# A change to a kernel

A Trainium2 kernel in raw Bass. Each change is traced through the code before it is run; then its result is given, and at the end why.

## The inputs

From the reference program:

~~~python
kernel_name = 'mk_vit_tower_cls_d1_tok_img256_r4_bac19c'
~~~

The reference program's inputs, by name, type and shape:

~~~text
x: float32 [8, 64, 128, 64]
cls_tok: float32 [1, 1, 64]
L0_tok_W: float32 [64, 1152]
L0_attn_WQ: float32 [64, 64]
L0_attn_WK: float32 [64, 64]
L0_attn_WV: float32 [64, 64]
L0_ffn_Wr: float32 [64, 8]
L0_ffn_br: float32 [8]
L0_ffn_W1: float32 [8, 64, 64]
L0_ffn_b1: float32 [8, 64]
L0_ffn_g1: float32 [8, 64]
L0_ffn_be1: float32 [8, 64]
L0_ffn_m1: float32 [8, 64]
L0_ffn_v1: float32 [8, 64]
L0_ffn_W2: float32 [8, 64, 64]
L0_ffn_b2: float32 [8, 64]
L0_ffn_g2: float32 [8, 64]
L0_ffn_be2: float32 [8, 64]
L0_ffn_m2: float32 [8, 64]
L0_ffn_v2: float32 [8, 64]
L0_ffn_Wo: float32 [8, 64, 64]
L0_ffn_bo: float32 [8, 64]
~~~

## The kernel

This version passes the check below. Parts that the changes do not touch are left out, as marked.

~~~python
from contextlib import ExitStack
import numpy as np
import concourse.bass as bass
from concourse import mybir
F32 = mybir.dt.float32
F32R = mybir.dt.float32r
ALU = mybir.AluOpType
ACT = mybir.ActivationFunctionType
AX = mybir.AxisListType.X
NB, C, T, V = 8, 64, 128, 64
D = 64
NTOK = 16
PATCH = 16
STEP = 8
S = V * NTOK
NT = S // 128
NF = PATCH // 2 + 1
NRI = 2 * NF
EVEN, ODD = (NF + 1) // 2, NF // 2
NEXP, NPAIR = 8, 4
CH = 512
QG = 4
SCALE = 1.0 / np.sqrt(D)
EPS_SUM = 1e-9
EPS_LN = 1e-5
EPS_BN = 1e-3
def dft_table():
# ... lines 28 to 35 left out
    out = np.zeros((128, 5, NRI))
    for half in range(2):
        for r in range(4):
            out[64 * half:64 * half + 64, r] = flat[4 * half + r]
    pad = flat[STEP:].sum(0)
    pad[2 * EVEN:] *= -1
    out[64:, 4] = pad
    return out.reshape(128, 5 * NRI).astype(np.float32)
def tower(nc, x, cls_tok, tok_W, WQ, WK, WV, Wr, br, W1, b1, g1, be1, m1, v1,
          W2, b2, g2, be2, m2, v2, Wo, bo, ident_in, dft_in, out):
    ctx = ExitStack()
    def sb(name, shape, dt=F32):
        return ctx.enter_context(nc.sbuf_tensor(name, shape, dt))
    def pb(name, shape, dt=F32):
        return ctx.enter_context(nc.psum_tensor(name, shape, dt))
    def sem(name):
        return ctx.enter_context(nc.semaphore(name))
    with ctx:
        XW = sb("XW", [128, NPAIR * (S + 128)])
        X1 = sb("X1", [128, 4096])
        X = [x_[:, 0:4096].rearrange("p (j r v) -> p j r v", j=16, r=4) for x_ in (XW, X1)]
        WB = XW[:, 0:4096].rearrange("p (e s) -> p e s", e=NEXP)
        Z = sb("Z", [128, S])
        Zv = Z[:, 0:CH].rearrange("p (v n) -> p v n", n=NTOK)
        H = sb("H", [128, NB, NT * D])
        xc = sb("xc", [128, NT, D])
        sq = sb("sq", [128, NT, D])
        e32 = [sb(f"e32_{i}", [128, NT, D]) for i in range(2)]
        prod = sb("prod", [128, NT, 2, D])
        xc2 = sb("xc2", [128, NT, D])
        e232 = sb("e232", [128, NT, D])
        facc = sb("facc", [128, 1, CH])
        eT = [sb(f"eT{i}", [128, CH]) for i in range(2)]
        G = [sb(f"G{i}", [128, S]) for i in range(2)]
        EP = sb("EP", [128, 3, S])
        PT = [sb(f"PT{g}", [128, 4 * (g + 1), CH]) for g in range(2)]
        UT = sb("UT", [128, CH])
        half_m = UT
        pv = sb("pv", [128, QG, D])
        ot = sb("ot", [128, QG, D])
        E2T = sb("E2T", [128, NB, CH])
        h1 = [h_.rearrange("p (c a s) -> p c a s", c=2, a=NPAIR)
              for h_ in (sb("h1", [128, 2 * NPAIR * CH])[:, :], X1[:, :])]
        t2b = sb("t2b", [128, NPAIR, CH])
        ident = sb("ident", [128, 128])
        dft = sb("dft", [128, 5, NRI])
        Wef = sb("Wef", [128, 5, 2, D])
        A32 = sb("A32", [128, 2, D])
        AT32 = sb("AT32", [64, D])
        qkv = sb("qkv", [64, 3, D])
        WVT = sb("WVT", [128, D])
        e0B = sb("e0B", [128, D])
        c0B = sb("c0B", [128, D])
        c1B = sb("c1B", [128, D])
        e0T = sb("e0T", [64, 128])
        ag = sb("ag", [128, 2, D])
        agT = sb("agT", [128, 4])
        v0B = sb("v0B", [128, D])
        w00 = sb("w00", [128, 1])
        W1f = sb("W1f", [128, NEXP * D])
        W2f = sb("W2f", [128, NPAIR, D])
        Wof = sb("Wof", [128, NEXP, D])
# ... lines 98 to 131 left out
        Hs = H[:, 2:8, :].rearrange("p b n -> p (b n)")
        dgs, s2B = Hs[:, 0:CH], Hs[:, CH:CH + NPAIR * D]
        EPs = EP[:, :, :].rearrange("p a n -> p (a n)")
        Wraw = EPs[0:64, 768:768 + NRI * C].rearrange("p (g c) -> p g c", c=C)
# ... lines 136 to 145 left out
        t2 = [[PT[1][:, e, :] for e in range(NEXP)],
              [(EPs[:, CH * e:CH * e + CH] if e < 4 else t2b[:, e - 4, :]) for e in range(NEXP)]]
        yT = [UT, Z[:, 0:CH]]
        Sp = [pb(f"Sp{i}", [128, 2 * CH]) for i in range(2)]
        PTp = [pb(f"PTp{i}", [128, CH]) for i in range(2)]
        MM = pb("MM", [128, 2 * CH])
        M0, M1 = MM[:, 0:CH], MM[:, CH:2 * CH]
        L1p = [[Sp[i][:, CH * c:CH * c + CH] for c in range(2)] for i in range(2)]
        L2p = [PTp[0], PTp[1]]
        ld_first, ld_w, ld_ffn, ld_bn, st_cls = (
# ... lines 156 to 161 left out
        n1_sum, n1_mean, n1_cent, n1_sq, n1_ss, n1_var, n1_rstd = (
            sem(n) for n in "n1_sum n1_mean n1_cent n1_sq n1_ss n1_var n1_rstd".split())
        e_done, sr_ready, sr_done, r0_done = (
            sem(n) for n in "e_done sr_ready sr_done r0_done".split())
        et_ready, et_done, g_ready, g0_done, g1_done = (
            sem(n) for n in "et_ready et_done g_ready g0_done g1_done".split())
        s_ready, max_done, negm_done, exp_done, tri_done, p_done, pt_ready, pt_done = (
            sem(n) for n in "s_ready max_done negm_done exp_done tri_done p_done pt_ready pt_done".split())
        u_ready, u_done, o_ready, p0_arg, p0_exp, p0_done, tot_done, rinv_done = (
            sem(n) for n in "u_ready u_done o_ready p0_arg p0_exp p0_done tot_done rinv_done".split())
        a0_done, ot_done, pv_done, pvs_done, h2_done = (
            sem(n) for n in "a0_done ot_done pv_done pvs_done h2_done".split())
        n2_sum, n2_mean, n2_cent, n2_sq, n2_ss, n2_var, n2_rstd = (
            sem(n) for n in "n2_sum n2_mean n2_cent n2_sq n2_ss n2_var n2_rstd".split())
        e2_done, facc_done, e2t_ready, e2t_done = (
            sem(n) for n in "e2_done facc_done e2t_ready e2t_done".split())
        passed_pool, passed_dve = (
            sem(n) for n in "passed_pool passed_dve".split())
        l1_ready, h1_done, l2_ready, t_done = (
            sem(n) for n in "l1_ready h1_done l2_ready t_done".split())
        l3_ready, y_done, tr_ready, oa_done, o_done, hw_done = (
            sem(n) for n in "l3_ready y_done tr_ready oa_done o_done hw_done".split())
        st_half = [sem(f"st_half{c}") for c in range(2)]
        once = {
            "pool_steps": """const_set const_set const_set const_set ag_z wr_z c_var c_rstd bn_var bn_m bn_rstd bn_scale bn_ms bn_shift
                bn_c2z bn_diag bn_w2
                k_h1 k_h2 k_var k_rstd""".split(),
            "act_steps": """a_copied a_copied a_copied a_copied bn_Tc c_sq c_e0Tc c_vecc c_vecc c_ag c_ag
                bn_row bn_neg bn_neg bn_c2 bn_c2
                k_exp k_sq k_eTc q_cmc q_exp q_bcc q_bcc q_bcc q_bcc q_wTc q_wTc
                c_h1 c_h1 c_h1 c_h1 c_y""".split(),
            "dve_steps": """c_sum c_mean c_cent wef_done wef_done c_ss c_e0 c_w00p c_w00
                k_max k_max2 k_neg k_p0 k_tot k_rc k_a0 k_sum k_mean k_cent k_ss k_e2
                bn_bo q_lga q_lgb q_mx q_sub q_sum q_rc q_w q_gx q_gx q_gx q_gx q_wbc c_t""".split(),
            "pe_steps": """wraw_T wraw_T wraw_T bn_T a_ready c_e0T c_vec bn_rows k_r0T k_eT q_lf q_lg
                q_bc q_bc q_bc q_bc q_wT q_wb c_l1 c_l2 c_l3 c_tr""".split(),
        }
        pool_steps, act_steps, dve_steps, pe_steps = (sem(engine) for engine in once)
        def nth(step, n):
            engine, = (steps for steps in once.values() if step in steps)
            return [0, *(place + 1 for place, name in enumerate(engine) if name == step)][max(n, 0)]
        def up_to_last(batches):
            return min(batches, NB) if isinstance(batches, int) else batches
        def at(value):
            return max(value, 0) if isinstance(value, int) else value
        def bc(ap, n):
            return ap.unsqueeze(2).to_broadcast([ap.shape[0], ap.shape[1], n])
        def bct(ap, n):
            return ap.unsqueeze(1).to_broadcast([ap.shape[0], n, ap.shape[1]])
        def Hb(b, t0=0, n=NT):
            return H[:, bass.ds(b, 1), t0 * D:(t0 + n) * D].rearrange("p a (t d) -> p (a t) d", d=D)
        def chunks(t):
            if t < QG:
                return [(t, 0, t + 1)]
            return [(QG + 2 * (t - QG), 0, QG), (QG + 2 * (t - QG) + 1, QG, t - QG + 1)]
        NCH = 12
        def place(t):
            return 2 * (t % QG) + t // QG
        block = ctx.enter_context(nc.Block())
        @block.sync
        def _(sp):
# ... lines 223 to 230 left out
            def load_x(b, q):
                sp.wait_ge(y_ready, at(b - 1))
                for half in range(2):
                    src = x[bass.ds(b, 1), :, :, :].rearrange("a c (j h r) v -> (a c) j h (r v)", h=2, r=4)
                    sp.dma_start(X[q][64 * half:64 * half + 64, :, :, :].rearrange("p j r v -> p j (r v)"),
                                 src[:, :, half, :]).then_inc(ld_x[q], 16)
            load_x(0, 0)
            load_x(1, 1)
            for half in range(2):
                sp.dma_start(W1f[64 * half:64 * half + 64, :].rearrange("p (e h) -> p e h", e=NEXP),
                               W1.rearrange("e d h -> d e h")).then_inc(ld_ffn, 16)
            for half in range(2):
                sp.dma_start(W2f[64 * half:64 * half + 64, :, :],
                               W2.rearrange("(a s) h k -> s h a k", s=2)[half, :, :, :]).then_inc(ld_ffn, 16)
            for half in range(2):
                sp.dma_start(Wof[64 * half:64 * half + 64, :, :], Wo.rearrange("e h k -> h e k")).then_inc(ld_ffn, 16)
            sp.wait_ge(pool_steps, nth("wr_z", 1))
            for c in range(2):
                sp.dma_start(WrB[64 * c:64 * c + 64, NEXP * c:NEXP * c + NEXP], Wr).then_inc(ld_ffn, 16)
            sp.dma_start(bo_s[:, :], bo).then_inc(ld_ffn, 16)
            sp.dma_start(brB[:, :], br.rearrange("(a e) -> a e", a=1).to_broadcast([128, NEXP])).then_inc(ld_ffn, 16)
            with sp.Fori(1, NB // 2) as j:
                load_x(2 * j, 0)
                load_x(2 * j + 1, 1)
            def store(k, b, c):
                sp.wait_ge(o_done, at(k + 2))
                dst = out[bass.ds(b, 1), 1 + CH * c:1 + CH * (c + 1), :].rearrange("a (t p) d -> p (a t) d", p=128)
                sp.dma_start(dst, O32[c][:, :, :]).then_inc(st_half[c], 16)
            sp.wait_ge(o_done, 1)
            sp.dma_start(out[:, 0, :], Oc[:, :]).then_inc(st_cls, 16)
            with sp.Fori(0, NB) as b:
                store(2 * b, b, 0)
                store(2 * b + 1, b, 1)
            sp.wait_ge(st_half[0], at(16 * NB))
            sp.wait_ge(st_half[1], at(16 * NB))
            sp.wait_ge(st_cls, 16)
        @block.gpsimd
        def _(pool):
            pool.memset(half_m[:, :], -0.5).then_inc(pool_steps, 1)
            pool.memset(onesf[:, :], 1.0).then_inc(pool_steps, 1)
            pool.memset(cst[:, :], 1.0 / NB).then_inc(pool_steps, 1)
            pool.wait_ge(pool_steps, nth("const_set", 3))
            pool.memset(cst[:, 8:16], -0.5).then_inc(pool_steps, 1)
            pool.memset(agT[:, :], 0.0).then_inc(pool_steps, 1)
            pool.memset(WrB[:, :], 0.0).then_inc(pool_steps, 1)
            pool.memset(facc[:, :, :], 0.0).then_inc(facc_done, 1)
            pool.wait_ge(ld_first, 48)
            pool.wait_ge(wt_copied, 3)
            for r in range(5):
                pool.wait_ge(odd_sum, at(r))
                pool.tensor_tensor(prO, WTo, bct(dft[:, r, 2 * EVEN:NRI], D), ALU.mult).then_inc(odd_mul, 1)
            pool.wait_ge(dve_steps, nth("c_ss", 1))
            pool.tensor_scalar(st[:, 2, 0:1], st[:, 1, 0:1], 1.0 / D, EPS_LN, ALU.mult, ALU.add).then_inc(pool_steps, 1)
            pool.wait_ge(pool_steps, nth("c_var", 1))
            pool.wait_ge(pool_steps, nth("const_set", 1))
            pool.tensor_tensor(st[:, 3, 0:1], st[:, 2, 0:1], half_m[:, 0:1], ALU.pow).then_inc(pool_steps, 1)
            pool.wait_ge(act_steps, nth("bn_Tc", 1))
            pool.tensor_scalar(bn[:, 1, :, :], bn[:, 1, :, :], 1.0, EPS_BN, ALU.mult, ALU.add).then_inc(pool_steps, 1)
            pool.tensor_tensor(bn[:, 2, :, :], bn[:, 2, :, :], bn[:, 3, :, :], ALU.subtract).then_inc(pool_steps, 1)
            pool.wait_ge(pool_steps, nth("bn_var", 1))
            pool.tensor_tensor(bn[:, 1, :, :], bn[:, 1, :, :], half_m[:, 0:2 * NPAIR].rearrange("p (l a) -> p l a", l=2),
                               ALU.pow).then_inc(pool_steps, 1)
            pool.wait_ge(pool_steps, nth("bn_rstd", 1))
            pool.tensor_tensor(bn_s[:, :, :], bn[:, 1, :, :], bn[:, 0, :, :], ALU.mult).then_inc(pool_steps, 1)
            pool.wait_ge(pool_steps, nth("bn_scale", 1))
            pool.tensor_tensor(bn[:, 2, :, :], bn[:, 2, :, :], bn_s[:, :, :], ALU.mult).then_inc(pool_steps, 1)
            pool.wait_ge(pool_steps, nth("bn_ms", 1))
            pool.tensor_tensor(bn_c[:, :, :], bn[:, 2, :, :], bn[:, 4, :, :], ALU.add).then_inc(pool_steps, 1)
            pool.wait_ge(pool_steps, nth("bn_shift", 1))
            pool.memset(c2sel[:, :], 0.0).then_inc(pool_steps, 1)
            pool.wait_ge(pool_steps, nth("bn_c2z", 1))
            pool.tensor_tensor(dgs.rearrange("p (a n) -> p a n", a=NPAIR), bct(ident[:, :], NPAIR), bc(bn_s[:, 1, :], 128),
                               ALU.mult).then_inc(pool_steps, 1)
            def ln1_rstd(b):
                pool.wait_ge(n1_ss, at(b + 1))
                pool.sem_inc(passed_pool)
                pool.tensor_scalar(st[:, 2, :], st[:, 1, :], 1.0 / D, EPS_LN, ALU.mult, ALU.add).then_inc(n1_var, 1)
                pool.wait_ge(n1_var, at(b + 1))
                pool.sem_inc(passed_pool)
                pool.tensor_tensor(st[:, 3, :], st[:, 2, :], cst[:, 8:8 + NT], ALU.pow).then_inc(n1_rstd, 1)
            def tri(b, t):
                pool.wait_ge(exp_done, at(8 * b + t + 1))
                pool.sem_inc(passed_pool)
                blk_ = EP[:, t % 2, 128 * t:128 * t + 128]
                pool.affine_select(out=blk_, in_=blk_, compare_op=ALU.is_ge, fill=0.0, base=0,
                                   pattern=[[-1, 128]], channel_multiplier=1).then_inc(tri_done, 1)
# ... lines 317 to 329 left out
            def ln2_rstd(b):
                pool.wait_ge(n2_ss, at(b + 1))
                pool.sem_inc(passed_pool)
                pool.tensor_scalar(st2[:, 2, :], st2[:, 1, :], 1.0 / D, EPS_LN, ALU.mult, ALU.add).then_inc(n2_var, 1)
                pool.wait_ge(n2_var, at(b + 1))
                pool.sem_inc(passed_pool)
                pool.tensor_tensor(st2[:, 3, :], st2[:, 2, :], cst[:, 8:8 + NT], ALU.pow).then_inc(n2_rstd, 1)
            def feat_sum(b):
                pool.wait_ge(e2t_done, at(b + 1))
                pool.sem_inc(passed_pool)
                pool.wait_ge(facc_done, at(b + 1))
                pool.sem_inc(passed_pool)
                pool.tensor_tensor(facc[:, :, :], facc[:, :, :], E2T[:, bass.ds(b, 1), :], ALU.add).then_inc(facc_done, 1)
            pool.wait_ge(ld_ffn, 16 * 10)
            pool.wait_ge(act_steps, nth("bn_row", 1))
            pool.tensor_tensor(W2f[:, :, :], W2f[:, :, :], s2B.rearrange("p (a n) -> p a n", a=NPAIR),
                               ALU.mult).then_inc(pool_steps, 1)
            pool.wait_ge(pool_steps, nth("const_set", 4))
            ln1_rstd(0)
            tri(0, 0)
# ... lines 350 to 369 left out
            def class_h():
                pool.wait_ge(dve_steps, nth("k_a0", 1))
                pool.tensor_tensor(ccx[:, :], v0B[0:8, :], clsS[:, 6:7].to_broadcast([8, D]), ALU.mult).then_inc(pool_steps, 1)
                pool.wait_ge(pool_steps, nth("k_h1", 1))
                pool.tensor_tensor(h2c[:, :], ccx[:, :], c0B[0:8, :], ALU.add).then_inc(pool_steps, 1)
            def class_rstd():
                pool.wait_ge(dve_steps, nth("k_ss", 1))
                pool.tensor_scalar(clsS[:, 10:11], clsS[:, 9:10], 1.0 / D, EPS_LN, ALU.mult, ALU.add).then_inc(pool_steps, 1)
                pool.wait_ge(pool_steps, nth("k_var", 1))
                pool.tensor_tensor(clsS[:, 11:12], clsS[:, 10:11], cst[0:8, 8:9], ALU.pow).then_inc(pool_steps, 1)
# ... lines 380 to 387 left out
            def resid(b, c):
                hb = Hb(b, QG * c, QG)
                pool.tensor_tensor(hb, hb, wob[:, QG * c:QG * c + QG, :], ALU.add).then_inc(hw_done, 1)
# ... lines 391 to 396 left out
        def _(act):
            def copy(dst, src):
                return act.activation(dst, src, ACT.Copy)
            for n in range(3):
                act.wait_ge(pe_steps, nth("wraw_T", n + 1))
                if n < 2:
                    src = Sp[n][:, 0:CH] if n == 0 else Sp[1][:, 0:CH]
                if n == 0:
                    copy(WTe[:, :, 0:5], Sp[0][:, 0:5 * D].rearrange("p (g d) -> p d g", d=D)).then_inc(wt_copied, 1)
                elif n == 1:
                    copy(WTe[:, :, 5:10], Sp[0][:, CH:CH + 5 * D].rearrange("p (g d) -> p d g", d=D)).then_inc(wt_copied, 1)
                else:
                    copy(WTo, Sp[1][:, 0:8 * D].rearrange("p (g d) -> p d g", d=D)).then_inc(wt_copied, 1)
            act.wait_ge(pe_steps, nth("a_ready", 1))
            for i in range(2):
                copy(A32[:, i, :], M1[:, 0:D]).then_inc(act_steps, 1)
            copy(AT32[:, :], M1[0:64, D:2 * D]).then_inc(act_steps, 1)
            copy(WVT[:, :], M1[:, 2 * D:3 * D]).then_inc(act_steps, 1)
            copy(bn[:, :, :, :], M1[:, 320:360].rearrange("p (n l a) -> p n l a", n=5, l=2)).then_inc(act_steps, 1)
            act.wait_ge(dve_steps, nth("c_cent", 1))
            act.activation(e0B[:, :], c1B[:, :], ACT.Square).then_inc(act_steps, 1)
            act.wait_ge(pe_steps, nth("c_e0T", 1))
            copy(e0T[:, :], M1[0:64, 3 * D:3 * D + 128]).then_inc(act_steps, 1)
            act.wait_ge(pe_steps, nth("c_vec", 1))
            copy(ag[:, :, :], M1[:, 0:2 * D].rearrange("p (a d) -> p a d", a=2)).then_inc(act_steps, 1)
            copy(v0B[:, :], M1[:, 2 * D:3 * D]).then_inc(act_steps, 1)
            act.wait_ge(pool_steps, nth("ag_z", 1))
            for c in range(2):
                copy(agT[64 * c:64 * c + 64, 2 * c:2 * c + 2], M1[64 * c:64 * c + 64, 384:386]).then_inc(act_steps, 1)
            def z_copy(b):
                act.wait_ge(y_ready, at(b + 1))
                act.wait_ge(zt_ready, at(b))
                copy(Zv, M0[:, :].rearrange("p (n v) -> p v n", n=NTOK)).then_inc(z_done, 1)
            def h_copy(b):
                act.wait_ge(zt_ready, at(b + 1))
                copy(Hb(b).rearrange("p (c i) d -> p c i d", c=2), M0[:, :].rearrange("p (i c d) -> p c i d", c=2, d=D))\
                    .then_inc(h_done, 1)
            def ln1_sq(b, q):
                act.wait_ge(n1_cent, at(b + 1))
                act.activation(sq[:, :, :], xc[:, :, :], ACT.Square).then_inc(n1_sq, 1)
            def et_copy(b, q):
                act.wait_ge(et_ready, at(b + 1))
                copy(eT[q][:, :], M1[:, :]).then_inc(et_done, 1)
            def sr_copy(b, q):
                act.wait_ge(sr_ready, at(b + 1))
                act.wait_ge(a0_done, at(2 * (b - 1)))
                copy(sr[q][:, :, :], PTp[1][:, 384:384 + 2 * NT].rearrange("p (t s) -> p t s", s=2)).then_inc(sr_done, 1)
            def g_copy(b, q):
                act.wait_ge(g_ready, at(b + 1))
                copy(G[q][:, CH:S], PTp[0][:, :]).then_inc(g1_done, 1)
                copy(G[q][:, 0:CH], M1[:, :]).then_inc(g0_done, 1)
            def expo(b, q, t):
                act.wait_ge(negm_done, at(8 * b + t + 1))
                act.wait_ge(p_done, at(8 * b + t - 1))
                n = 128 * (t + 1)
                act.activation(EP[:, t % 2, 0:n], Sp[t % 2][:, 0:n], ACT.Exp, bias=negm[q][:, t:t + 1],
                               scale=SCALE).then_inc(exp_done, 1)
            def pt_copy(b, t):
                for i, k0, n in chunks(t):
                    act.wait_ge(pt_ready, at(NCH * b + i + 1))
                    g, tq = t // QG, t % QG
                    if tq == 0:
                        act.wait_ge(u_ready, at(2 * (b - 1) + g + 1))
                    copy(PT[g][:, k0:k0 + n, 128 * tq:128 * tq + 128],
                         PTp[i % 2][:, 0:128 * n].rearrange("p (k q) -> p k q", q=128)).then_inc(pt_done, 1)
            def u_copy(b, g):
                act.wait_ge(u_ready, at(2 * b + g + 1))
                act.wait_ge(o_ready, at(2 * b + g))
                copy(UT[:, :], M1[:, :]).then_inc(u_done, 1)
            def class_exp(b, g):
                act.wait_ge(p0_arg, at(2 * b + g + 1))
                act.activation(pz[:, 1, :], pz[:, 0, :], ACT.Exp).then_inc(p0_exp, 1)
            def ln2_sq(b):
                act.wait_ge(n2_cent, at(b + 1))
                act.wait_ge(e2t_ready, at(b))
                act.activation(e232[:, :, :], xc2[:, :, :], ACT.Square).then_inc(n2_sq, 1)
            def e2t_copy(b):
                act.wait_ge(e2t_ready, at(b + 1))
                copy(E2T[:, bass.ds(b, 1), :], M1[:, :].unsqueeze(1)).then_inc(e2t_done, 1)
            z_copy(0)
            h_copy(0)
            ln1_sq(0, 0)
            act.wait_ge(pe_steps, nth("bn_rows", 1))
            copy(s2B, PTp[0][:, 0:NPAIR * D]).then_inc(act_steps, 1)
            act.wait_ge(pool_steps, nth("bn_c2z", 1))
            for s, c2 in enumerate((PTp[0][:, 256:260], PTp[1][:, 256:260])):
                act.activation(negc2[:, s:NEXP:2], c2, ACT.Copy, scale=-1.0).then_inc(act_steps, 1)
            for s, c2 in enumerate((PTp[0][0:64, 256:260], PTp[1][0:64, 256:260])):
                copy(c2sel[:, (NEXP + 1) * s::2 * (NEXP + 1)], c2).then_inc(act_steps, 1)
            et_copy(0, 0)
            g_copy(0, 0)
            sr_copy(0, 0)
            z_copy(1)
            expo(0, 0, 0)
            h_copy(1)
            def body(b, q, first=False, last=False, y_next=True):
                for t in range(NT):
                    if t > 0:
                        pt_copy(b, t - 1)
                    elif not first:
                        pt_copy(b - 1, NT - 1)
                    if t == 5 and not last:
                        sr_copy(b + 1, 1 - q)
                    if t == 3 and not last:
                        et_copy(b + 1, 1 - q)
                    if t == 4 and not last:
                        g_copy(b + 1, 1 - q)
                    if t == 7 and y_next:
                        z_copy(b + 2)
                    if t < NT - 1:
                        expo(b, q, t + 1)
                    elif not last:
                        expo(b + 1, 1 - q, 0)
                    if t == 7 and y_next:
                        h_copy(b + 2)
                    if t == 0 and not last:
                        ln1_sq(b + 1, 1 - q)
                    if not first:
# ... lines 515 to 517 left out
                        if t == 4:
                            ln2_sq(b - 1)
                        if t == 7 and last:
                            act.wait_ge(dve_steps, nth("k_cent", 1))
                            act.activation(e2c[:, :], ccx[:, :], ACT.Square).then_inc(act_steps, 1)
                        if t == 7:
                            e2t_copy(b - 1)
                    if t == 5:
                        class_exp(b, 0)
                        u_copy(b, 0)
                    if t == 3 and last:
                        act.wait_ge(dve_steps, nth("k_neg", 1))
                        act.activation(clsS[:, 3:4], clsS[:, 2:3], ACT.Exp).then_inc(act_steps, 1)
            def h1_pair(b, p):
                for c in range(2):
                    act.wait_ge(l1_ready, at(8 * b + 2 * p + c + 1))
                    act.wait_ge(l2_ready, at(8 * (b - 1) + 2 * p - 6))
                    act.activation(h1[b % 2][:, c, p, :], L1p[p % 2][c], ACT.Relu, bias=c1[:, p:p + 1],
                                   scale=s1[:, p:p + 1]).then_inc(h1_done, 1)
# ... lines 537 to 553 left out
            act.wait_ge(dve_steps, nth("bn_bo", 1))
            copy(e2cT[:, :], M0[0:64, 128:136]).then_inc(act_steps, 1)
            copy(f64[:, :], M0[0:64, 144:272]).then_inc(act_steps, 1)
            h1_pair(1, 1)
            h1_pair(1, 2)
# ... lines 559 to 566 left out
            act.wait_ge(pe_steps, nth("q_wT", 1))
            copy(wT[:, 0:S], MM[0:8, :]).then_inc(act_steps, 1)
            copy(wT[:, S:S + 128], Sp[0][0:8, 0:128]).then_inc(act_steps, 1)
            def y_copy(b, c):
                act.wait_ge(l3_ready, at(4 * b + 4))
                act.wait_ge(tr_ready, at(2 * b + c - 1))
                copy(yT[c][:, :], (M0, M1)[c][:, :]).then_inc(y_done, 1)
            act.wait_ge(pe_steps, nth("c_l1", 1))
            for p in range(NPAIR):
# ... lines 576 to 579 left out
            act.wait_ge(pe_steps, nth("c_l3", 1))
            copy(yTc[:, :], M1[0:64, 320:328]).then_inc(act_steps, 1)
            h1_pair(2, 2)
            h1_pair(2, 3)
# ... lines 584 to 595 left out
        def _(dve):
# ... lines 597 to 616 left out
            dve.reduce_sum(st[:, 1, 0:1], e0B[:, :], AX).then_inc(dve_steps, 1)
            dve.wait_ge(pool_steps, nth("c_rstd", 1))
            dve.tensor_scalar(e0B[:, :], c1B[:, :], st[:, 3, 0:1], None, ALU.mult).then_inc(dve_steps, 1)
            dve.wait_ge(act_steps, nth("c_vecc", 2))
# ... lines 621 to 624 left out
            def ln1_centre(b):
                dve.wait_ge(h_done, at(b + 1))
                dve.sem_inc(passed_dve)
                dve.reduce_sum(st[:, 0, :], Hb(b), AX).then_inc(n1_sum, 1)
                dve.wait_ge(n1_sum, at(b + 1))
                dve.tensor_scalar(st[:, 0, :], st[:, 0, :], -1.0 / D, None, ALU.mult).then_inc(n1_mean, 1)
                dve.wait_ge(n1_mean, at(b + 1))
                dve.tensor_tensor(xc[:, :, :], Hb(b), bc(st[:, 0, :], D), ALU.add).then_inc(n1_cent, 1)
            def ln1_ss(b, q):
                dve.wait_ge(n1_sq, at(b + 1))
                dve.reduce_sum(st[:, 1, :], sq[:, :, :], AX).then_inc(n1_ss, 1)
            def ln1_e(b, q):
                dve.wait_ge(n1_rstd, at(b + 1))
                dve.wait_ge(u_ready, at(2 * (b - 1)))
                dve.tensor_tensor(e32[q][:, :, :].rearrange("p (i c) d -> p c i d", c=2),
                                  xc[:, :, :].rearrange("p (c i) d -> p c i d", c=2),
                                  st[:, 3, :].rearrange("p (c i) -> p c i", c=2).unsqueeze(3).to_broadcast([128, 2, QG, D]),
                                  ALU.mult).then_inc(e_done, 1)
            def ln1_sr(b, q):
                dve.wait_ge(sr_done, at(b + 1))
                dve.reduce_max(r0max[:, bass.ds(b, 1)], sr[q][:, :, 1], AX).then_inc(r0_done, 1)
            def smax(b, q, t):
                dve.wait_ge(s_ready, at(8 * b + t + 1))
                dve.reduce_max(rmax[:, t:t + 1], Sp[t % 2][:, :], AX).then_inc(max_done, 1)
                dve.wait_ge(max_done, at(8 * b + t + 1))
                dve.tensor_scalar(negm[q][:, t:t + 1], rmax[:, t:t + 1], sr[q][:, place(t), 0:1], -SCALE,
                                  ALU.max, ALU.mult).then_inc(negm_done, 1)
            def mask(b, q, t):
                dve.wait_ge(tri_done, at(8 * b + t + 1))
                dve.wait_ge(pt_ready, at(NCH * b + (chunks(t)[0][0])))
                n = 128 * (t + 1)
                dve.scalar_tensor_tensor(out=EP[:, 2, 0:n], in0=Sp[t % 2][:, 0:n], scalar=0.0, in1=EP[:, t % 2, 0:n],
                                         op0=ALU.not_equal, op1=ALU.mult,
                                         accum_out=rsum[q][:, t:t + 1]).then_inc(p_done, 1)
            def class_arg(b, q, g):
                ts = slice(QG * g, QG * g + QG)
                dve.wait_ge(pv_done, at(2 * b + g))
                dve.scalar_tensor_tensor(out=pz[:, 0, :], in0=sr[q][:, g:NT:2, 0], scalar=SCALE, in1=negm[q][:, ts],
                                         op0=ALU.mult, op1=ALU.add).then_inc(p0_arg, 1)
# ... lines 664 to 676 left out
            def o_norm(b, g):
                dve.wait_ge(o_ready, at(2 * b + g + 1))
                dve.wait_ge(h2_done, at(2 * b + g))
                dve.tensor_tensor(ot[:, :, :], M1[:, 0:QG * D].rearrange("p (t d) -> p t d", d=D), bc(pz[:, 3, :], D),
                                  ALU.mult).then_inc(ot_done, 1)
            def ln2_centre(b):
                dve.wait_ge(h2_done, at(2 * b + 2))
                dve.sem_inc(passed_dve)
                dve.reduce_sum(st2[:, 0, :], Hb(b), AX).then_inc(n2_sum, 1)
                dve.wait_ge(n2_sum, at(b + 1))
                dve.tensor_scalar(st2[:, 0, :], st2[:, 0, :], -1.0 / D, None, ALU.mult).then_inc(n2_mean, 1)
                dve.wait_ge(n2_mean, at(b + 1))
                dve.tensor_tensor(xc2[:, :, :], Hb(b), bc(st2[:, 0, :], D), ALU.add).then_inc(n2_cent, 1)
            def ln2_ss(b):
                dve.wait_ge(n2_sq, at(b + 1))
                dve.reduce_sum(st2[:, 1, :], e232[:, :, :], AX).then_inc(n2_ss, 1)
            def ln2_e(b):
                dve.wait_ge(n2_rstd, at(b + 1))
                dve.tensor_tensor(e2tok, xc2[:, :, :].rearrange("p (c i) d -> p c i d", c=2),
                                  st2[:, 3, :].rearrange("p (c i) -> p c i", c=2).unsqueeze(3).to_broadcast([128, 2, QG, D]),
                                  ALU.mult).then_inc(e2_done, 1)
# ... lines 698 to 702 left out
            def class_max():
                dve.wait_ge(pe_steps, nth("k_r0T", 1))
                dve.reduce_max(clsS[:, 0:1], M0[0:8, 0:128], AX).then_inc(dve_steps, 1)
                dve.wait_ge(dve_steps, nth("k_max", 1))
                dve.tensor_scalar(clsS[:, 1:2], clsS[:, 0:1], w00[0:8, 0:1], -SCALE, ALU.max, ALU.mult).then_inc(dve_steps, 1)
                dve.wait_ge(dve_steps, nth("k_max2", 1))
                dve.scalar_tensor_tensor(out=clsS[:, 2:3], in0=w00[0:8, 0:1], scalar=SCALE, in1=clsS[:, 1:2],
                                         op0=ALU.mult, op1=ALU.add).then_inc(dve_steps, 1)
            def class_weight():
                dve.wait_ge(act_steps, nth("k_exp", 1))
                dve.scalar_tensor_tensor(out=clsS[:, 4:5], in0=w00[0:8, 0:1], scalar=0.0, in1=clsS[:, 3:4],
                                         op0=ALU.not_equal, op1=ALU.mult).then_inc(dve_steps, 1)
                dve.wait_ge(dve_steps, nth("k_p0", 1))
                dve.tensor_scalar(clsS[:, 5:6], clsS[:, 4:5], EPS_SUM, None, ALU.add).then_inc(dve_steps, 1)
                dve.wait_ge(dve_steps, nth("k_tot", 1))
                dve.reciprocal(clsS[:, 5:6], clsS[:, 5:6]).then_inc(dve_steps, 1)
                dve.wait_ge(dve_steps, nth("k_rc", 1))
                dve.tensor_tensor(clsS[:, 6:7], clsS[:, 4:5], clsS[:, 5:6], ALU.mult).then_inc(dve_steps, 1)
            def class_centre():
                dve.wait_ge(pool_steps, nth("k_h2", 1))
                dve.reduce_sum(clsS[:, 7:8], h2c[:, :], AX).then_inc(dve_steps, 1)
                dve.wait_ge(dve_steps, nth("k_sum", 1))
                dve.tensor_scalar(clsS[:, 8:9], clsS[:, 7:8], -1.0 / D, None, ALU.mult).then_inc(dve_steps, 1)
                dve.wait_ge(dve_steps, nth("k_mean", 1))
                dve.tensor_scalar(ccx[:, :], h2c[:, :], clsS[:, 8:9], None, ALU.add).then_inc(dve_steps, 1)
            def class_ss():
                dve.wait_ge(act_steps, nth("k_sq", 1))
                dve.reduce_sum(clsS[:, 9:10], e2c[:, :], AX).then_inc(dve_steps, 1)
# ... lines 731 to 808 left out
            def spread(i):
                for s in range(2):
                    w_ = gw9[:, 0:NT, 2 * i + s].rearrange("p (j c) -> p j c", c=2).unsqueeze(3).to_broadcast([128, QG, 2, D])
                    ins = dve.tensor_copy(gx[i % 2][:, QG * s:QG * s + QG, :].rearrange("p j (c d) -> p j c d", c=2), w_)
                ins.then_inc(dve_steps, 1)
            def gated(b, p):
                for s in range(2):
                    e = 2 * p + s
                    dve.wait_ge(l2_ready, at(8 * b + e + 1))
                    dve.wait_ge(l3_ready, at(4 * (b - 1) + p - 3))
                    dve.scalar_tensor_tensor(out=t2[b % 2][e], in0=L2p[s][:, :], scalar=negc2[:, e:e + 1], in1=WB[:, e, :],
                                             op0=ALU.max, op1=ALU.mult).then_inc(t_done, 1)
            def out_add(b, c):
                dve.wait_ge(tr_ready, at(2 * b + c + 1))
                dve.wait_ge(hw_done, at(2 * b + c + 2))
                dve.wait_ge(st_half[c], at(16 * b))
                y = (M0, M1)[c][:, :].rearrange("p (t s d) -> p t s d", s=2, d=D)
                dve.tensor_tensor(O32[c][:, :, :], y[:, :, 0, :], Hb(b, QG * c, QG), ALU.add).then_inc(oa_done, 1)
                dve.wait_ge(oa_done, at(2 * b + c + 1))
                dve.tensor_tensor(O32[c][:, :, :], y[:, :, 1, :], O32[c][:, :, :], ALU.add).then_inc(o_done, 1)
# ... lines 829 to 863 left out
        def _(pe):
            ON = dict(start=True, stop=True)
# ... lines 866 to 881 left out
            def y_piece(b, q, n):
# ... lines 883 to 885 left out
                for c in range(2):
                    vs = slice(32 * c, 32 * c + 32)
                    if n < 4:
                        pe.matmul(M0[64 * c:64 * c + 64, :], Wef[:, n, 0, :], X[q][:, :, n, vs],
                                  start=(n == 0), stop=False, skip_group_check=True)
                    else:
                        pe.matmul(M0[64 * c:64 * c + 64, 0:CH - 32], Wef[:, n - 4, 1, :], X[q][:, 1:16, n - 4, vs],
                                  start=False, stop=False, skip_group_check=True)
                if n == 7:
                    for c in range(2):
                        ins = pe.matmul(M0[64 * c:64 * c + 64, CH - 32:CH], Wef[:, 4, 1, :], X[q][:, 15, 3, 32 * c:32 * c + 32],
                                        start=False, stop=True, skip_group_check=True)
                    ins.then_inc(y_ready, 1)
            def z_turn(b):
                pe.wait_ge(z_done, at(b + 1))
                for i in range(QG):
                    ins = pe.transpose(M0[:, 128 * i:128 * i + 128], Z[:, 128 * i:128 * i + 128], ident[:, :])
                ins.then_inc(zt_ready, 1)
            def e_turn(b, q):
                pe.wait_ge(e_done, at(b + 1))
                pe.wait_ge(ot_done, at(2 * (b - 1)))
                for i in range(QG):
                    ins = pe.transpose(M1[:, 128 * i:128 * i + 128], e32[q][:, 2 * i:2 * i + 2, :], ident[:, :])
                ins.then_inc(et_ready, 1)
            def g_pair(b, q):
                pe.wait_ge(et_done, at(b + 1))
                pe.wait_ge(pt_done, at(NCH * (b - 1) + 3))
                for c in range(2):
                    rows = slice(64 * c, 64 * c + 64)
                    ins = pe.matmul((M1, PTp[0])[c][:, :], A32[rows, :, :], eT[q][rows, :], **ON)
                ins.then_inc(g_ready, 1)
            def sr_turn(b, q):
                pe.wait_ge(pt_done, at(NCH * (b - 1) + 4))
                for i in range(QG):
                    ins = pe.matmul(PTp[1][:, 384 + 4 * i:388 + 4 * i], eT[q][:, 128 * i:128 * i + 128], agT[:, :], **ON)
                ins.then_inc(sr_ready, 1)
            def score(b, q, t):
                if t < QG:
                    pe.wait_ge(g0_done, at(b + 1))
                else:
                    pe.wait_ge(g1_done, at(b + 1))
                pe.wait_ge(p_done, at(8 * b + t - 1))
                for c in range(2):
                    rows = slice(64 * c, 64 * c + 64)
                    ins = pe.matmul(Sp[t % 2][:, CH * c:CH * c + CH], G[q][rows, 128 * t:128 * t + 128], eT[q][rows, :], **ON)
                ins.then_inc(s_ready, 1)
            def p_turn(b, t):
                for i, k0, n in chunks(t):
                    pe.wait_ge(p_done, at(8 * b + t + 1))
                    pe.wait_ge(pt_done, at(NCH * b + i - 1))
                    if i == 1:
                        pe.wait_ge(sr_done, 1)
                    if i == 7:
                        pe.wait_ge(sr_done, up_to_last(b + 2))
                    if i == QG:
                        pe.wait_ge(g1_done, up_to_last(b + 2))
                    for k in range(n):
                        ins = pe.transpose(PTp[i % 2][:, 128 * k:128 * k + 128],
                                           EP[:, 2, 128 * (k0 + k):128 * (k0 + k) + 128], ident[:, :])
                    ins.then_inc(pt_ready, 1)
            def u_group(b, q, g):
                pe.wait_ge(pt_done, at(NCH * b + (NCH if g else QG)))
                pe.wait_ge(ot_done, at(2 * b + g))
                if g == 0:
                    pe.wait_ge(g0_done, up_to_last(b + 2))
                else:
                    pe.wait_ge(e2t_done, at(b))
                nk = QG * (g + 1)
                for k in range(nk):
                    q0 = 128 * max(0, k - QG * g)
                    half = slice(D * (k % 2), D * (k % 2) + D)
                    ins = pe.matmul(M1[half, q0:CH], e32[q][:, place(k), :], PT[g][:, k, q0:CH],
                                    start=(k < 2), stop=(k >= nk - 2), skip_group_check=True)
                ins.then_inc(u_ready, 1)
            def o_group(b, g):
                pe.wait_ge(u_done, at(2 * b + g + 1))
                for i in range(QG):
                    rows = slice(0, D if g == 0 and i == 0 else 128)
                    ins = pe.matmul(M1[:, D * i:D * i + D], UT[rows, 128 * i:128 * i + 128], WVT[rows, :], **ON)
                ins.then_inc(o_ready, 1)
            def e2_turn(b):
                pe.wait_ge(e2_done, at(b + 1))
                for i in range(QG):
                    ins = pe.transpose(M1[:, 128 * i:128 * i + 128], e232[:, 2 * i:2 * i + 2, :], ident[:, :])
                ins.then_inc(e2t_ready, 1)
            pe.wait_ge(dve_steps, nth("wef_done", 2))
            for n in range(4):
                y_piece(0, 0, n)
            pe.wait_ge(dve_steps, nth("c_e0", 1))
            pe.wait_ge(act_steps, nth("bn_Tc", 1))
            pe.transpose(M1[0:64, 3 * D:3 * D + 128], e0B[:, :], ident[:, :]).then_inc(pe_steps, 1)
            pe.wait_ge(act_steps, nth("c_e0Tc", 1))
            pe.matmul(M1[:, 0:D], e0T[:, :], AT32[:, :], **ON)
            pe.matmul(M1[:, D:2 * D], e0T[:, :], A32[0:64, 0, :], **ON)
            for c in range(2):
                pe.matmul(M1[64 * c:64 * c + 64, 384:385], AT32[:, :], e0T[:, 0:1], **ON)
            pe.matmul(M1[:, 385:386], A32[0:64, :, :], e0T[:, 0:1], **ON)
            pe.matmul(M1[:, 2 * D:3 * D], e0T[:, :], WVT[0:64, :], **ON).then_inc(pe_steps, 1)
            for n in range(4, 8):
                y_piece(0, 0, n)
            z_turn(0)
            pe.wait_ge(pool_steps, nth("bn_diag", 1))
            for s in range(2):
                pe.matmul(PTp[0][64 * s:64 * s + 64, 0:NPAIR * D], onesf[:, 0:64],
                          dgs.rearrange("p (a n) -> p a n", a=NPAIR)[:, :, 64 * s:64 * s + 64], **ON)
            for c in range(2):
                for s in range(2):
                    rows = slice(64 * s, 64 * s + 64)
                    ins = pe.matmul(PTp[s][64 * c:64 * c + 64, 256:260], ident[rows, rows], bn_c[rows, 1, :], **ON)
            ins.then_inc(pe_steps, 1)
            for n in range(8):
# ... lines 997 to 1050 left out
            def layer1(b, p):
                pe.wait_ge(e2t_done, at(b + 1))
                for c in range(2):
# ... lines 1054 to 1061 left out
                    pe.matmul(L1p[p % 2][c], W1f[rows, 128 * p:128 * p + 128],
                              E2T[rows, b, :], **ON).then_inc(l1_ready, 1)
            def layer2(b, p):
                if b == 0 and p == 0:
                    pe.wait_ge(pt_done, at(NCH * NB))
                pe.wait_ge(t_done, at(8 * b + 2 * p))
                pe.wait_ge(h1_done, at(8 * b + 2 * p + 2))
                for c in range(2):
                    for s in range(2):
                        rows = slice(64 * s, 64 * s + 64)
                        ins = pe.matmul(L2p[s][64 * c:64 * c + 64, :], W2f[rows, p, :], h1[b % 2][rows, c, p, :], **ON)
                        if c == 1:
                            ins.then_inc(l2_ready, 1)
            def layer3(b, j):
                if j == 0:
                    pe.wait_ge(o_done, at(2 * b + 1))
                pe.wait_ge(t_done, at(8 * b + 2 * j + 2))
                for s in range(2):
                    for c in range(2):
                        rows = slice(64 * c, 64 * c + 64)
                        ins = pe.matmul((M0, M1)[c][64 * s:64 * s + 64, :], Wof[rows, 2 * j + s, :], t2[b % 2][2 * j + s][rows, :],
                                        start=(j == 0), stop=(j == NPAIR - 1), skip_group_check=True)
                ins.then_inc(l3_ready, 1)
            def turn_out(b, c):
                pe.wait_ge(y_done, at(2 * b + c + 1))
                for i in range(QG):
                    ins = pe.transpose((M0, M1)[c][:, 128 * i:128 * i + 128], yT[c][:, 128 * i:128 * i + 128], ident[:, :])
                ins.then_inc(tr_ready, 1)
            def weight_rows(i):
                pe.wait_ge(dve_steps, nth("q_gx", i + 1))
                if i == 1:
                    pe.wait_ge(h1_done, 14)
                if i == 2:
                    pe.wait_ge(act_steps, nth("q_bcc", 1))
                if i == 3:
                    pe.wait_ge(h1_done, 16)
                for t in range(NT):
                    ins = pe.transpose((MM, Sp[0], MM, Sp[1])[i][:, 128 * t:128 * t + 128], gx[i % 2][:, t, :], ident[:, :])
                ins.then_inc(pe_steps, 1)
# ... lines 1101 to 1112 left out
            pe.transpose(M0[0:64, 128:136], e2c[:, :], ident[0:8, 0:8])
            pe.matmul(M0[0:64, 144:272], e2c[:, :], onesf[0:8, 0:128], **ON).then_inc(pe_steps, 1)
            layer1(1, 0)
            layer1(1, 1)
# ... lines 1117 to 1119 left out
            for i in range(QG):
                pe.matmul(M0[:, 16 * i:16 * i + 16], facc[:, 0, 128 * i:128 * i + 128], WrB[:, :], **ON)
            pe.matmul(M0[:, 64:72], f64[:, :], WrB[0:64, 0:NEXP], **ON).then_inc(pe_steps, 1)
            layer1(1, 2)
            pe.wait_ge(ot_done, at(2 * NB))
# ... lines 1125 to 1193 left out
_INS = ['x', 'cls_tok', 'L0_tok_W', 'L0_attn_WQ', 'L0_attn_WK', 'L0_attn_WV', 'L0_ffn_Wr', 'L0_ffn_br', 'L0_ffn_W1',
        'L0_ffn_b1', 'L0_ffn_g1', 'L0_ffn_be1', 'L0_ffn_m1', 'L0_ffn_v1', 'L0_ffn_W2', 'L0_ffn_b2', 'L0_ffn_g2',
        'L0_ffn_be2', 'L0_ffn_m2', 'L0_ffn_v2', 'L0_ffn_Wo', 'L0_ffn_bo']
_OUTS = [((NB, S + 1, D), 'float32')]
def kernel(**inputs):
# ... lines 1199 to 1208 left out
    for name, a in arrays.items():
        args.append(nc.dram_tensor(name, a.shape, _mybir.dt.from_np(a.dtype), kind="ExternalInput").ap())
    for i, (shape, dtype) in enumerate(_OUTS):
        dt = _mybir.dt.from_np(_np.dtype(dtype))
        args.append(nc.dram_tensor(f"out_{i}_dram", shape, dt, kind="ExternalOutput").ap())
# ... lines 1214 to 1218 left out
~~~

## The check

Each version is built for the chip and then run in the instruction-level simulator with its race detector on. The run must end, and the outputs must be finite and agree with the reference within bounds. A version can fail by a data race, a semaphore race, a deadlock, NaN or inf, wrong values, a read of memory that it has not written, or a refusal by the build. The simulator fills memory that was never written with NaN and refuses most reads of bytes that still belong to an earlier tile.

## Change 1, to the kernel above

~~~diff
--- before.py
+++ after.py
@@ -70,6 +70,7 @@
         EP = sb("EP", [128, 3, S])
         PT = [sb(f"PT{g}", [128, 4 * (g + 1), CH]) for g in range(2)]
         UT = sb("UT", [128, CH])
+        U2 = [sb("U0", [128, CH]), UT]
         half_m = UT
         pv = sb("pv", [128, QG, D])
         ot = sb("ot", [128, QG, D])
@@ -183,7 +184,7 @@
             sem(n) for n in "l3_ready y_done tr_ready oa_done o_done hw_done".split())
         st_half = [sem(f"st_half{c}") for c in range(2)]
         once = {
-            "pool_steps": """const_set const_set const_set const_set ag_z wr_z c_var c_rstd bn_var bn_m bn_rstd bn_scale bn_ms bn_shift
+            "pool_steps": """const_set const_set const_set const_set ag_z wr_z u0_z c_var c_rstd bn_var bn_m bn_rstd bn_scale bn_ms bn_shift
                 bn_c2z bn_diag bn_w2
                 k_h1 k_h2 k_var k_rstd""".split(),
             "act_steps": """a_copied a_copied a_copied a_copied bn_Tc c_sq c_e0Tc c_vecc c_vecc c_ag c_ag
@@ -273,6 +274,7 @@
             pool.memset(cst[:, 8:16], -0.5).then_inc(pool_steps, 1)
             pool.memset(agT[:, :], 0.0).then_inc(pool_steps, 1)
             pool.memset(WrB[:, :], 0.0).then_inc(pool_steps, 1)
+            pool.memset(U2[0][:, 0:128], 0.0).then_inc(pool_steps, 1)
             pool.memset(facc[:, :, :], 0.0).then_inc(facc_done, 1)
             pool.wait_ge(ld_first, 48)
             pool.wait_ge(wt_copied, 3)
@@ -461,8 +463,13 @@
                          PTp[i % 2][:, 0:128 * n].rearrange("p (k q) -> p k q", q=128)).then_inc(pt_done, 1)
             def u_copy(b, g):
                 act.wait_ge(u_ready, at(2 * b + g + 1))
-                act.wait_ge(o_ready, at(2 * b + g))
-                copy(UT[:, :], M1[:, :]).then_inc(u_done, 1)
+                act.wait_ge(o_ready, at(2 * b + g - 1))
+                if g == 0:
+                    act.wait_ge(pool_steps, nth("u0_z", 1))
+                    copy(U2[0][0:64, :], M1[0:64, :]).then_inc(u_done, 1)
+                    copy(U2[0][64:128, 128:CH], M1[64:128, 128:CH]).then_inc(u_done, 1)
+                else:
+                    copy(U2[1][:, :], M1[:, :]).then_inc(u_done, 1)
             def class_exp(b, g):
                 act.wait_ge(p0_arg, at(2 * b + g + 1))
                 act.activation(pz[:, 1, :], pz[:, 0, :], ACT.Exp).then_inc(p0_exp, 1)
@@ -953,15 +960,15 @@
                 nk = QG * (g + 1)
                 for k in range(nk):
                     q0 = 128 * max(0, k - QG * g)
-                    half = slice(D * (k % 2), D * (k % 2) + D)
+                    top = D if k % 4 in (1, 2) else 0
+                    half = slice(top, top + D)
                     ins = pe.matmul(M1[half, q0:CH], e32[q][:, place(k), :], PT[g][:, k, q0:CH],
                                     start=(k < 2), stop=(k >= nk - 2), skip_group_check=True)
                 ins.then_inc(u_ready, 1)
             def o_group(b, g):
-                pe.wait_ge(u_done, at(2 * b + g + 1))
+                pe.wait_ge(u_done, at(3 * b + g + 2))
                 for i in range(QG):
-                    rows = slice(0, D if g == 0 and i == 0 else 128)
-                    ins = pe.matmul(M1[:, D * i:D * i + D], UT[rows, 128 * i:128 * i + 128], WVT[rows, :], **ON)
+                    ins = pe.matmul(M1[:, D * i:D * i + D], U2[g][:, 128 * i:128 * i + 128], WVT[:, :], **ON)
                 ins.then_inc(o_ready, 1)
             def e2_turn(b):
                 pe.wait_ge(e2_done, at(b + 1))
~~~

### Trace

1. The hunks in order.
 - `U2 = [sb("U0", [128, CH]), UT]`: one new fp32 SBUF tensor, 2048 bytes per partition, and a second name for `UT`.
 - `once["pool_steps"]`: `u0_z` goes in after `wr_z`, so later places move up by one.
 - Pool: `memset(U2[0][:, 0:128], 0.0)` increments `pool_steps`.
 - `u_copy`: the `o_ready` threshold drops by one. g=0 becomes two copies into `U2[0]` with two `u_done` increments; g=1 is one copy into `UT`.
 - `u_group`: the output half is picked by `k % 4 in (1, 2)`.
 - `o_group`: waits `3*b + g + 2`, reads `U2[g]` with all 128 rows and all of `WVT`.

2. Space. The printed tensors through `Wof` come to about 180 thousand bytes per partition, out of roughly 208 KiB that the Trainium skill's SBUF page gives as usable. Further allocations are in lines left out, so the total cannot be formed. The growth is 2 KiB and remains a small open risk.

3. Does the step table still match Pool's program order? Increments run: `half_m` 1, `onesf` 2, `cst` 3, `cst[:, 8:16]` 4, `agT` 5, `WrB` 6, `U2[0]` 7, then `c_var` 8. The list reads four `const_set`, `ag_z`, `wr_z`, `u0_z`, `c_var`. So `nth("u0_z", 1)` is 7 and `c_var` is 8. The memset of `facc` increments `facc_done`, not this semaphore. Printed waits go through `nth`, so they shift with the table.

4. Accumulation for g=0, `nk` = 4:
 - k=0: half 0:64, columns 0:512, start.
 - k=1: half 64:128, columns 128:512, start.
 - k=2: half 64:128, columns 256:512, stop.
 - k=3: half 0:64, columns 384:512, stop.
 Does k=2 or k=3 add onto something unset? k=1 set columns 128:512 in quadrants 2 and 3, and k=0 set 0:512 in quadrants 0 and 1. The PSUM page's zero region is bank × written quadrants, so k=1's start leaves k=0's bits alone. Each later matmul adds onto live partial sums.

5. g=1, `nk` = 8. Half 0:64 receives k=0,3,4,7 and half 64:128 receives k=1,2,5,6. Here q0 is 0 for k≤4, then 128, 256, 384 for k=5,6,7. Both starts, k=0 and k=1, cover 0:512. The stops are k=6 (lower half) and k=7 (upper half), the last of each. Every k is used once over its former columns; only the half that holds its sum differs.

6. Does moving a term between halves change the result? `o_group` contracts over 128 rows. `WVT` is filled by `copy(WVT[:, :], M1[:, 2 * D:3 * D])`, and the passing kernel already contracts `UT` rows 0:128 against it to merge the halves. For that sum to be right for arbitrary k parity, both halves hold the same weight, so a term may sit in either. The printed part does not show the PE write of that block (left out), but the old k=2 in the upper half and k=1 in the lower need equal weights too. The difference is rounding order.

7. Coverage of the g=0 copy. `M1[0:64, :]` is wholly written by k=0. `M1[64:128, 128:CH]` is wholly written by k=1. `M1[64:128, 0:128]` is not written by this group and is not read. Both copies are 64 partitions starting at 0 or 64, fp32 PSUM to SBUF on ScalarE, with matching shapes.

8. Coverage of the g=0 read. `o_group` i=0 takes `U2[0][:, 0:128]`: rows 0:64 from the first copy, rows 64:128 from the memset zeros. Columns 128:512 come from both copies. No later printed write touches `U2[0][64:128, 0:128]`; `y_copy` and `half_m` use `UT`. So the zeros last through b=7 and contribute 0 × a finite weight. This replaces the old restriction of `rows` to D for i=0.

9. Is the memset ordered before ACT's overwrite of rows 0:64 and before PE's read? ACT has `act.wait_ge(pool_steps, nth("u0_z", 1))`, value 7, ahead of the copies. Pool's increment is attached to the memset, and the GPSIMD page makes completion mean the data has landed on all cores. PE waits on `u_done`, which ACT raises after that wait, so the edge Pool → ACT → PE exists. Pool reaches the memset before its loads are waited for, so no cycle arises.

10. `u_done` counts. b=0: g=0 gives 1 and 2, g=1 gives 3. b=1: 4, 5, 6. b=7: 22, 23, 24. `o_group` waits 2 and 3 at b=0, 5 and 6 at b=1, 23 and 24 at b=7. At g=0 the wait covers both copies, so PE does not write `M1` while ACT reads it. A wait for 2 would need both copies of (0,0), since ScalarE's queue is strict FIFO and only ACT increments. Other `u_done` waits are not printed; `p0_rest`, `add_rest` and parts of the bodies are left out.

11. Reuse of the buffers. `o_ready` is 1 after (0,0), 2 after (0,1), 3 after (1,0). At b=1, g=0 the copy waits 1·2+0−1 = 1, the last read of `U2[0]`. At b=1, g=1 it waits 2, the last read of `UT`. At b=7 the values are 13 and 14, matching (6,0) and (6,1). At b=0 the thresholds are 0. For symbolic b of at least 1, `at` passes a positive value.

12. Can the weaker wait expose `M1`? The copy still waits `u_ready` at 2b+g+1, and `u_group` waits `ot_done` at 2b+g, so DVE has finished reading the previous product before PE overwrites the bank. The buffer wait never guarded that.

13. `UT` as `half_m`. Pool's reads end at `bn_rstd`. ACT waits for `bn_c2z`, a later place, before its first `expo`, and `UT` is now first overwritten by `u_copy(0, 1)`, later than before. At the end, `y_copy` c=0 writes `UT` after `l3_ready`, raised by PE matmuls issued after `o_group(7, 1)`; matmuls complete in program order. That edge is intact.

14. Weighing. The riskiest new access is PE's read of `U2[0][64:128, 0:128]`, which only the memset fills; `act.wait_ge(pool_steps, nth("u0_z", 1))` followed by the `u_done` wait closes it. The counts, the halves and the reuse thresholds agree. What remains is an unseen wait on `u_done` in left-out lines and 2 KiB of SBUF. The forecast is that the version passes.

Verdict before the run: it passes the check (chance of passing: 88 in 100).

### Result

The version passed the check. It also gave the right result on a Trainium2 chip.

## Why change 1 passed

A near version failed with a data race:

~~~text
RaceCondition: Serialization hazard (Pool instruction with Q7 core 4 writing SBUF partitions 64-79 then Pool instruction with Q7 core 0 writing SBUF partitions 64-79): the earlier instruction is Pool instruction #10 and engine Pool is only synchronized with Pool instructions through #7 when the current instruction issues; two Q7 cores both reading, or both writing, the same 16 SBUF partitions at the same time can corrupt data and hang the Pool engine (seen on trn2 hardware). Make the Pool engine wait for the earlier instruction's completion before it issues the current one.
Earlier instruction:
[cut]
~~~

From that version to this one:

~~~diff
--- before.py
+++ after.py
@@ -275,5 +275,5 @@
             pool.memset(agT[:, :], 0.0).then_inc(pool_steps, 1)
             pool.memset(WrB[:, :], 0.0).then_inc(pool_steps, 1)
-            pool.memset(U2[0][64:128, 0:128], 0.0).then_inc(pool_steps, 1)
+            pool.memset(U2[0][:, 0:128], 0.0).then_inc(pool_steps, 1)
             pool.memset(facc[:, :, :], 0.0).then_inc(facc_done, 1)
             pool.wait_ge(ld_first, 48)
~~~

The easiest place to break is the new `pool.memset(U2[0][:, 0:128], 0.0)`. Only partitions 64 to 127 of those columns need zeros, because `copy(U2[0][0:64, :], M1[0:64, :])` fills the rest before `o_group` reads all 128 rows.

The near version cleared just `U2[0][64:128, 0:128]`. The deciding rule comes from the message and the settled core map: Q7 cores are counted from the operand's start partition, and two cores must not both write the same 16 partitions at the same time. Starting at 64, core 0 writes partitions 64-79. The preceding memset starts at 0, so there core 4 writes them. The buffers differ, yet the partitions clash.

The message puts Pool instruction #10 first, with Pool synchronized only through #7. The one printed wait among these memsets is `nth("const_set", 3)`. If #7 is the third memset, then #10 is `pool.memset(WrB[:, :], 0.0)`; that pairing is likely, not named.

The full-height memset starts at 0 like its neighbours, so each core keeps its own partitions and no extra wait is needed. The surplus zeros in rows 0:64 are harmless: ACT waits for `u0_z` before overwriting them. The `u_done` and `o_ready` thresholds also agree with the increments.

The trace in hindsight. Steps 8 to 11 carry the forecast: zeros before the first read, the `u_done` counts 2, 3, 5, 6, 23, 24 and the reuse waits 13 and 14 at b=7. All recount correctly.

The gap is step 9, which orders the memset against ACT and PE but never against the neighbouring Pool memsets. Step 14 accordingly ranks PE's read as riskiest and misses the core-to-partition clash that the near version met.

Step 13's claim that the matmuls are "issued after `o_group(7, 1)`" rests on left-out lines. Step 6's equal `WVT` halves are inferred from the old contraction. The pass settles the 2 KiB of space and shows no failure from unseen `u_done` waits.

To carry over. When a change adds a Pool instruction on a partition slice beside other Pool instructions with no completion wait between them, count each one's Q7 cores from its start partition and check that no two cores touch the same 16 SBUF partitions, even in different tensors.
